# A change to a kernel

A Trainium2 kernel in raw Bass. Each change is traced through the code before it is run; then its result is given, and at the end why.

## The inputs

From the reference program:

~~~python
kernel_name = 'mk_adj_resnorm_d2_adj_r2_4db42d'
_drawn_inputs = setup_inputs
def setup_inputs(seed: int=0):
    np.random.seed(seed)
    _w = jnp.asarray
    def _rec_inputs():
        import jax
        import jax.numpy as jnp
        _gk = jax.random.key(seed)
        x = -0.0002928 + 1 * jax.random.normal(jax.random.fold_in(_gk, 1), (4096, 256), jnp.float32)
        _w = (1.0 + jnp.arange(4096, dtype=jnp.float32)) ** (-0.5)
        _w = _w / _w.mean()
        _pij = jnp.clip(0.00195312 * _w[:, None] * _w[None, :], 0.0, 1.0)
        _a = jax.random.uniform(jax.random.fold_in(_gk, 2), (4096, 4096)) < _pij
        adj = _a.astype(jnp.int32)
        return (x, adj)
    x, adj = _rec_inputs()
    def _L0_gnn_setup():
        import jax, jax.numpy as jnp
        import numpy as np
        EPS = 1e-08
        key = jax.random.key(seed)
        k1, k2, k3 = jax.random.split(key, 3)
        N, IN_DIM, OUT_DIM = (4096, 256, 256)
        h = jax.random.normal(k1, (N, IN_DIM), dtype=jnp.float32)
        adj = jax.random.randint(k2, (N, N), 0, 2, dtype=jnp.int32)
        W = jax.random.normal(k3, (OUT_DIM, IN_DIM), dtype=jnp.float32) * (1.0 / np.sqrt(IN_DIM))
        return {'h': h, 'adj': adj, 'W': W}
    _L0_gnn_all = _L0_gnn_setup()
    _L0_gnn_in = {k: v for k, v in _L0_gnn_all.items() if k in ('W',)}
    del _L0_gnn_all
    def _L1_gnn_setup():
        import jax, jax.numpy as jnp
        import numpy as np
        N, D_IN, D_OUT = (4096, 256, 256)
        key = jax.random.key(seed)
        ks = jax.random.split(key, 8)
        scale_in = 1.0 / np.sqrt(D_IN)
        scale_cat = 1.0 / np.sqrt(2 * D_OUT)
        return {'x': jax.random.normal(ks[0], (N, D_IN), dtype=jnp.float32), 'adj': jax.random.randint(ks[1], (N, N), 0, 2, dtype=jnp.int32), 'W_self': jax.random.uniform(ks[2], (D_IN, D_OUT), jnp.float32, -scale_in, scale_in), 'b_self': jax.random.uniform(ks[3], (D_OUT,), jnp.float32, -scale_in, scale_in), 'W_nb': jax.random.uniform(ks[4], (D_IN, D_OUT), jnp.float32, -scale_in, scale_in), 'b_nb': jax.random.uniform(ks[5], (D_OUT,), jnp.float32, -scale_in, scale_in), 'W_comb': jax.random.uniform(ks[6], (2 * D_OUT, D_OUT), jnp.float32, -scale_cat, scale_cat), 'b_comb': jax.random.uniform(ks[7], (D_OUT,), jnp.float32, -scale_cat, scale_cat)}
    _L1_gnn_all = _L1_gnn_setup()
    _L1_gnn_in = {k: v for k, v in _L1_gnn_all.items() if k in ('W_self', 'b_self', 'W_nb', 'b_nb', 'W_comb', 'b_comb')}
    del _L1_gnn_all
    return {'x': x, 'adj': adj, 'L0_gnn_W': _L0_gnn_in['W'], 'L1_gnn_W_self': _L1_gnn_in['W_self'], 'L1_gnn_b_self': _L1_gnn_in['b_self'], 'L1_gnn_W_nb': _L1_gnn_in['W_nb'], 'L1_gnn_b_nb': _L1_gnn_in['b_nb'], 'L1_gnn_W_comb': _L1_gnn_in['W_comb'], 'L1_gnn_b_comb': _L1_gnn_in['b_comb']}
def setup_inputs(seed=0):
    import zlib
    import numpy as np
    out = dict(_drawn_inputs(seed))
    spreads = {}
    factors = {'L1_gnn_b_self': 6.225, 'L1_gnn_b_nb': 5.271, 'L1_gnn_b_comb': 3.169}
    for name, (base, spread) in spreads.items():
        noise = np.random.default_rng([zlib.crc32(name.encode()), seed]).standard_normal(out[name].shape)
        drawn = base * np.exp(spread * noise) if base else spread * noise
        out[name] = jnp.asarray(drawn.astype(out[name].dtype))
    for name, factor in factors.items():
        out[name] = (out[name] * factor).astype(out[name].dtype)
    return out
~~~

## The kernel

This version passes the check below. Parts that the changes do not touch are left out, as marked.

~~~python
from contextlib import ExitStack
import concourse.bass as bass
from concourse import mybir
F32, F16, F8, I32, U8 = (mybir.dt.float32, mybir.dt.float16, mybir.dt.float8e4, mybir.dt.int32,
                          mybir.dt.uint8)
ALU = mybir.AluOpType
ACT = mybir.ActivationFunctionType
AX = mybir.AxisListType
P = 128
N, D = 4096, 256
KD = D // P
NB = N // P
# ... lines 13 to 24 stand in the diff
LN_EPS = 1e-5
UNIT_SCALE = 4096.0
PROB_SCALE = 4096.0
FEAT_RANGE = 16384.0
NORM_SCALE = 2048.0
EPS_MATTERS_BELOW = 0.5
def wait(engine, semaphore, value):
    if not (isinstance(value, int) and value <= 0):
        engine.wait_ge(semaphore, value)
def wait_apart(engine, semaphore, value, passed):
    wait(engine, semaphore, value)
    if not isinstance(value, int):
        engine.sem_inc(passed, 1)
def tiles_before(a):
    pairs = sum(G - 1 - k for k in range(a))
    return GB * a + STEP_TILES * pairs, GB * (a + pairs), (GB * a + STEP_TILES * pairs) // 2
class Steps:
    def __init__(self, engine, semaphore, base):
        self.engine, self.semaphore, self.base, self.count = engine, semaphore, base, 0
    def step(self, instruction):
        instruction.then_inc(self.semaphore, 1)
        self.count += 1
        return self.base + self.count
    def join(self, value):
        self.engine.wait_ge(self.semaphore, value)
def gnn_program(nc, xT, x, adjT, w0T, w_selfT, b_self, w_nbT, b_nb, w_comb, b_comb, out):
    mask_spill = nc.dram_tensor("mask_spill", [G, P, NB, GW], U8, kind="Internal").ap()
# ... lines 52 to 59 left out
    with ctx:
        def sb(name, shape, dt):
            return ctx.enter_context(nc.sbuf_tensor(name, shape, dt))
        def sem(name):
            return ctx.enter_context(nc.semaphore(name))
        big = sb("big", [P, G, GB * (AUG + D) // 2], F32)
        big16 = big[:, :, :].bitcast(F16)
        def wh_of(g):
            return big[:, g, 0:GB * D].rearrange("p (b d) -> p b d", d=D)
# ... lines 69 to 80 left out
        unit = work[:, 4 * GW:8 * GW].bitcast(F16).rearrange("p (r h b d) -> p r h b d", r=2, h=2, b=GB)
# ... lines 82 to 87 left out
        mgroup = sb("mgroup", [P, 2, NB * GW], F8)
        setup_w = mgroup[:, 0, :].bitcast(F32)
        w_selfT_sb = setup_w[:, 0:KD * D].rearrange("p (k n) -> p k n", k=KD)
        w_nbT_sb = setup_w[:, KD * D:2 * KD * D].rearrange("p (k n) -> p k n", k=KD)
        w_comb_sb = setup_w[:, 2 * KD * D:4 * KD * D].rearrange("p (k n) -> p k n", k=2 * KD)
        norm_bc = mgroup[:, 1, :].bitcast(F32)
        w0T_sb = sb("w0T_sb", [P, KD, D], F32)
        mixw = sb("mixw", [P, 2 * KD, D], F32)
        bias_col = sb("bias_col", [P, 2 * KD], F32)
        agg_rows = sb("agg_rows", [P, 2 * D], F32)
        agg = agg_rows[:, :].rearrange("p (r d) -> p r d", r=2)
        bias_wide = agg_rows[:, :].rearrange("p (k m) -> p k m", k=2 * KD)
        bias_comb = sb("bias_comb", [1, D], F32)
        bias_bc = sb("bias_bc", [P, D], F32)
        ident = sb("ident", [P, P], F32)
        ident16 = sb("ident16", [P, P], F16)
        ones = sb("ones", [P, P], F32)
# ... lines 105 to 109 left out
        nsq = sb("nsq", [P, NB], F32)
        nsq_safe = sb("nsq_safe", [P, NB], F32)
        unit_mul = sb("unit_mul", [P, NB], F32)
        rnorm = sb("rnorm", [P, NB], F32)
        norm = sb("norm", [P, NB], F32)
        norm_row = sb("norm_row", [NB, P], F32)
        adj_diag = sb("adj_diag", [P, NB], I32)
        diag_a = sb("diag_a", [P, NB], F32)
        diag_b = sb("diag_b", [P, NB], F32)
        diag_e = sb("diag_e", [P, NB], F32)
        diag_w = sb("diag_w", [P, NB], F32)
# ... lines 121 to 124 left out
        extremes = sb("extremes", [P, 2], F32)
        scale_row = sb("scale_row", [1, 4], F32)
        scales = sb("scales", [P, 2], F32)
        eps_flag = sb("eps_flag", [1, 1], I32)
# ... lines 129 to 136 left out
        ps = ctx.enter_context(nc.psum_tensor("ps", [P, 8, GW], F32))
        def wh_ps(slot, b):
            return ps[:, 2 * slot + b // 2, (b % 2) * D:(b % 2 + 1) * D]
        def unitT_ps(slot, half):
            return ps[:, 4 + 2 * half + slot, :].bitcast(F16).rearrange("p (k i) -> p k i", k=KD)
        def score_ps(tile):
            return ps[:, tile % 2, :]
        def turned_ps(u, width):
            return ps[:, 2 + u, 0:width]
# ... lines 146 to 156 stand in the diff
        xT_loaded = [sem(f"xT_loaded{i}") for i in range(4)]
        setup_loaded = sem("setup_loaded")
        diag_loaded = sem("diag_loaded")
        consts_cleared = sem("consts_cleared")
        consts_ready = sem("consts_ready")
        ones_ready = sem("ones_ready")
        wh_done = sem("wh_done")
        nsq_ready = sem("nsq_ready")
# ... lines 165 to 170 stand in the diff
        unitT_lo_ready = sem("unitT_lo_ready")
        bias_wide_ready = sem("bias_wide_ready")
        setup_done = sem("setup_done")
        setup_copied = sem("setup_copied")
        extremes_ready = sem("extremes_ready")
        extremes_turned = sem("extremes_turned")
        norms_copied = sem("norms_copied")
        norm_row_stored = sem("norm_row_stored")
        norm_bc_loaded = sem("norm_bc_loaded")
        scale_row_ready = sem("scale_row_ready")
        scales_done = sem("scales_done")
        scales_ready = sem("scales_ready")
        flag_ready = sem("flag_ready")
        diag_arg_ready = sem("diag_arg_ready")
        diag_exp_ready = sem("diag_exp_ready")
# ... lines 186 to 188 left out
        mask_stored = [sem(f"mask_stored{i}") for i in range(4)]
# ... lines 190 to 197 left out
        attn_copied = sem("attn_copied")
# ... lines 199 to 201 left out
        x1_ready = sem("x1_ready")
        x1_stored = sem("x1_stored")
        feat_hi_step = sem("feat_hi_step")
        x1_ones_ready = sem("x1_ones_ready")
        summed_ready = sem("summed_ready")
        deg_step = sem("deg_step")
        dve_step = sem("dve_step")
        damp_step = sem("damp_step")
        mgroup_loaded = [sem(f"mgroup_loaded{i}") for i in range(2)]
        xb_loaded = [sem(f"xb_loaded{i}") for i in range(GB)]
        agg_done = sem("agg_done")
        rdeg_ready = sem("rdeg_ready")
        agg_ready = sem("agg_ready")
# ... lines 215 to 223 left out
        def _(sync):
# ... lines 225 to 240 left out
            def store_direct(a, b, m, slot):
                sync.dma_start(mask_spill[a, :, bass.ds(b * GB + 2 * m, 2), :],
                               mask[:, slot, :].bitcast(U8).rearrange("p (s i) -> p s i", s=2)).then_inc(mask_stored[slot], 16)
            def store_turned(a, b, h, slot):
                sync.dma_start(mask_spill[b, :, a * GB:(a + 1) * GB, h * HW:(h + 1) * HW],
                               mask[:, slot, :].bitcast(U8).rearrange("p (s i) -> p s i", s=GB)).then_inc(mask_stored[slot], 16)
# ... lines 247 to 253 left out
            sync.wait_ge(norms_copied, 1)
            sync.dma_start(norm_row_dram[:, :], norm_row[:, :]).then_inc(norm_row_stored, 16)
# ... lines 256 to 264 left out
            def pair(a, b, last):
                u0 = tiles_before(a)[2] + 2
                for m in range(4):
# ... lines 268 to 270 left out
                        store_direct(a, b, m // 2, slot)
                    else:
                        store_turned(a, b, m // 2, slot)
                    if not last:
                        load_unit(a, b + 1, m, slot)
                    elif m < 2:
# ... lines 277 to 282 stand in the diff
                    with sync.Fori(a + 1, G - 1) as b:
                        pair(a, b, False)
                if a < G - 1:
                    pair(a, G - 1, True)
                if a:
# ... lines 288 to 298 stand in the diff
            sync.wait_ge(x1_ready, NB)
            sync.dma_start(x1_spill[G - 1], rows[:, :, :]).then_inc(x1_stored, 16)
            sync.wait_ge(x1_stored, 16 * G)
            def load_xb(ig, q):
                sync.dma_start(xres[:, q, :], x1_spill[ig, :, q, :]).then_inc(xb_loaded[q], 16)
            for q in range(GB):
                load_xb(0, q)
            def finish(ig, slot, last_pair):
                for q in range(GB):
                    wait_apart(sync, y_ready, ig * GB + q + 1, sync_passed)
                    sync.dma_start(out_v[ig * GB + q], rows[:, q, :]).then_inc(y_stored[q], 16)
                    if not (last_pair and slot == 1):
                        load_xb(ig + 1, q)
                if not last_pair:
                    load_mgroup(ig + 2, slot)
            with sync.Fori(0, NPAIR - 1) as pair:
                finish(pair * 2, 0, False)
# ... lines 316 to 321 left out
        def _(pool):
            pool.memset(ident[:, :], 0.0).then_inc(consts_cleared, 1)
            pool.memset(ident16[:, :], 0.0).then_inc(consts_cleared, 1)
            pool.memset(ones[:, :], 1.0).then_inc(ones_ready, 1)
# ... lines 326 to 328 left out
            pool.memset(minus_half[:, :], -0.5).then_inc(ones_ready, 1)
# ... lines 330 to 333 left out
            pool.wait_ge(ones_ready, 2)
            pool.dma_start(w_selfT_sb, w_selfT.rearrange("(k p) n -> p k n", p=P)).then_inc(setup_loaded, 16)
            pool.dma_start(w_nbT_sb, w_nbT.rearrange("(k p) n -> p k n", p=P)).then_inc(setup_loaded, 16)
            pool.dma_start(w_comb_sb, w_comb.rearrange("(k p) n -> p k n", p=P)).then_inc(setup_loaded, 16)
            with nc.allow_non_contiguous_dma(reason="biases as columns, the diagonal: single elements"):
                pool.dma_start(bias_col[:, 0:KD], b_self.rearrange("(k p) -> p k", p=P)).then_inc(setup_loaded, 16)
                pool.dma_start(bias_col[:, KD:2 * KD], b_nb.rearrange("(k p) -> p k", p=P)).then_inc(setup_loaded, 16)
                pool.dma_start(bias_comb[:, :], b_comb.rearrange("(a n) -> a n", a=1)).then_inc(setup_loaded, 16)
                pool.dma_start(adj_diag[:, :], adj_diag_v).then_inc(diag_loaded, 16)
            def norms(g):
                cols = slice(g * GB, (g + 1) * GB)
                pool.wait_ge(nsq_ready, g + 1)
                pool.tensor_tensor(nsq_safe[:, cols], nsq[:, cols], tiny[:, :], ALU.add).then_inc(pool_step, 1)
# ... lines 347 to 349 left out
                pool.tensor_tensor(norm[:, cols], nsq[:, cols], rnorm[:, cols], ALU.mult).then_inc(pool_step, 1)
                pool.wait_ge(pool_step, g * 3 + 3)
                pool.tensor_tensor(unit_mul[:, cols], rnorm[:, cols], unit_scale[:, :], ALU.mult).then_inc(norm_ready, 1)
            for g in range(G):
                norms(g)
            def inv_std(b, q):
                pool.wait_ge(moments_ready, b + 1)
                pool.tensor_tensor(var_eps[:, q:q + 1], meanvar[:, q, 1:2], ln_eps[:, :], ALU.add).then_inc(pool_step, 1)
                pool.wait_ge(pool_step, PHASE0_POOL + 1 + b)
                pool.tensor_tensor(rstd[:, q:q + 1], var_eps[:, q:q + 1], minus_half[:, 0:1], ALU.pow).then_inc(rstd_ready, 1)
            with pool.Fori(0, 2 * G) as ig:
                for q in range(GB):
                    inv_std(ig * GB + q, q)
        @block.scalar
        def _(act):
            def squares(g):
                act.wait_ge(wh_copied, g + 1)
                wait(act, nsq_ready, g)
                for b in range(GB):
                    ins = act.activation(rows[:, b, :], wh_of(g)[:, b, :], ACT.Square,
                                         accum_out=nsq[:, g * GB + b:g * GB + b + 1])
                ins.then_inc(nsq_ready, 1)
# ... lines 372 to 388 stand in the diff
                wait_apart(act, score_done, t + 1, act_passed)
                with act.If(eps_matters == 1):
                    wait_apart(act, score_damped, f + 1, act_passed)
                wait(act, prob_ready, t - GB + 1)
                act.activation(expo[:, r, :], score_ps(r), ACT.Exp, scale=1.0 / (UNIT_SCALE * UNIT_SCALE)).then_inc(exp_ready, 1)
            def heads(t, s):
                act.wait_ge(prob_ready, t + 1)
                wait(act, attn_done, t - GB + 1)
                act.activation(prob_hi[:, s, :], prob[:, s, :], ACT.Copy, scale=PROB_SCALE).then_inc(prob_hi_ready, 1)
            def unit_mask(u_slot, s, stored):
                wait_apart(act, mask_stored[u_slot], stored, act_passed)
                act.activation(mask[:, u_slot, :], prob[:, s:s + 2, :].rearrange("p r i -> p (r i)"), ACT.Sign,
                               saturate=False).then_inc(mask_ready, 1)
            def diagonal(a):
                t0, f0, u0 = tiles_before(a)
# ... lines 404 to 411 left out
            def pair(a, b):
                t0, f0, u0 = (first + more for first, more in zip(tiles_before(a), (GB, GB, 2)))
# ... lines 414 to 418 left out
                    if j in (2, 3):
                        exponentials(tile(j + 2), n * GB + (f0 + j), j)
                    heads(tile(j), j % GB)
                    if j % 2:
                        m = j // 2
                        unit_mask((u0 + m) % 4, (j - 1) % GB, n * 16 + 16 * ((u0 + m) // 4))
# ... lines 425 to 430 stand in the diff
                        pair(a, b)
                if a < G - 1:
                    pair(a, G - 1)
            def mean_and_transposes(b, slot):
                act.wait_ge(agg_done, b + 1)
                act.wait_ge(rdeg_ready, b + 1)
                wait(act, tr_done, b - 1)
                act.activation(agg[:, slot, :], agg_ps(slot, D), ACT.Copy, scale=rdeg[:, slot:slot + 1]).then_inc(agg_ready, 1)
                act.wait_ge(tr_done, b + 1)
                wait(act, dense_done, b - 1)
                act.activation(trT[:, slot].rearrange("p k i -> p (k i)"), tr_ps(slot), ACT.Copy).then_inc(tr_ready, 1)
            mean_and_transposes(0, 0)
            mean_and_transposes(1, 1)
            with act.Fori(1, NB // 2) as h:
                mean_and_transposes(h * 2, 0)
# ... lines 446 to 469 stand in the diff
                                                   in1=unit[:, g % 2, 0, b, :], op0=ALU.mult, op1=ALU.subtract)
                ins.then_inc(unit_ready, 1)
# ... lines 472 to 505 stand in the diff
                grp = bass.ds(g * GB, GB)
                dve.tensor_scalar(feat_hi[:, grp, 0:D], wh_of(g), scales[:, 0:1], None, ALU.mult).then_inc(feat_hi_step, 1)
                dve.wait_ge(feat_hi_step, g + 1)
# ... lines 509 to 516 stand in the diff
                    dve.wait_ge(score_done, t + 1)
                    n_i = norm_bc[:, a * GW:(a + 1) * GW]
                    n_j = norm[:, bass.ds(jb, 1)]
                    dve.tensor_scalar(damp[:, 0, :], n_i, n_j, COS_EPS, ALU.mult, ALU.add).then_inc(damp_step, 1)
                    dve.wait_ge(damp_step, f * 3 + 1)
                    dve.reciprocal(damp[:, 1, :], damp[:, 0, :]).then_inc(damp_step, 1)
                    dve.wait_ge(damp_step, f * 3 + 2)
                    dve.scalar_tensor_tensor(out=damp[:, 0, :], in0=n_i, scalar=n_j, in1=damp[:, 1, :],
                                             op0=ALU.mult, op1=ALU.mult).then_inc(damp_step, 1)
                    dve.wait_ge(damp_step, f * 3 + 3)
                    dve.tensor_tensor(score_ps(r), score_ps(r), damp[:, 0, :], ALU.mult).then_inc(score_damped, 1)
            def mask_direct(t, f, r, s, u, u_slot, loaded):
                dve.wait_ge(exp_ready, f + 1)
                dve.wait_ge(adj_loaded[u_slot], loaded)
                wait(dve, prob_hi_ready, t - GB + 1)
                wait(dve, mask_ready, u - 1)
                dve.scalar_tensor_tensor(out=prob[:, s, :], in0=adj_sb[:, u_slot, (s % 2) * GW:(s % 2 + 1) * GW], scalar=0.0,
                                         in1=expo[:, r, :], op0=ALU.is_gt, op1=ALU.mult).then_inc(prob_ready, 1)
            def mask_turned(t, s, u, u_slot, loaded):
                dve.wait_ge(score_done, t + 1)
                dve.wait_ge(adj_loaded[u_slot], loaded)
                wait(dve, prob_hi_ready, t - GB + 1)
                wait(dve, mask_ready, u - 1)
                dve.scalar_tensor_tensor(out=prob[:, s, :], in0=adj_sb[:, u_slot, (s % 2) * GW:(s % 2 + 1) * GW], scalar=0.0,
                                         in1=score_ps(s), op0=ALU.is_gt, op1=ALU.mult).then_inc(prob_ready, 1)
            def tails(t, s):
                dve.wait_ge(prob_hi_ready, t + 1)
                dve.wait_ge(prob_ready, t + 1)
                dve.scalar_tensor_tensor(out=prob_lo[:, s, :], in0=prob[:, s, :], scalar=PROB_SCALE, in1=prob_hi[:, s, :],
                                         op0=ALU.mult, op1=ALU.subtract).then_inc(prob_lo_ready, 1)
            def turned_out(a, b, h, t):
                wait_apart(dve, attn_done, t + 1, dve_passed)
                for u in range(2):
                    to = partial_of(b)[:, 2 * h + u, :]
                    if a == 0:
                        ins = dve.tensor_copy(to, turned_ps(u, D + 1))
                    else:
                        ins = dve.tensor_tensor(to, to, turned_ps(u, D + 1), ALU.add)
                    ins.then_inc(turned_copied, 1)
            def attention_out(a, t):
                dve.wait_ge(attn_done, t + 1)
                for q in range(GB):
                    dve.scalar_tensor_tensor(out=summed[:, q, 0:D + 1], in0=feat_hi[:, a * GB + q, 0:D + 1],
                                             scalar=diag_w[:, a * GB + q:a * GB + q + 1], in1=attn_ps(q, D + 1),
                                             op0=ALU.mult, op1=ALU.add).then_inc(attn_copied, 1)
# ... lines 562 to 609 left out
            def pair(a, b, first, between):
# ... lines 611 to 615 left out
                for j in range(STEP_TILES):
                    u = u0 + j // 2
                    loaded = n * 16 + 16 * (u // 4 + 1)
                    if j == 3 and not first:
# ... lines 620 to 627 left out
                        mask_turned(tile(j), j % GB, n * 4 + u, u % 4, loaded)
                    if j:
                        tails(tile(j - 1), (j - 1) % GB)
                    if between:
                        between.pop(0)()
                tails(tile(STEP_TILES - 1), GB - 1)
# ... lines 634 to 639 stand in the diff
                if a + 1 + len(unrolled) < G - 1:
                    with dve.Fori(a + 1 + len(unrolled), G - 1) as b:
                        pair(a, b, False, None)
                if a < G - 1:
                    pair(a, G - 1, a == G - 2, between)
                for piece in between:
                    piece()
                last_direct = tiles_before(a + 1)[0] - (3 if a < G - 1 else 1)
# ... lines 648 to 651 left out
            after_layer0 = chain.base + chain.count
            def invert_degree(b, slot):
                dve.wait_ge(agg_done, b + 1)
                wait(dve, agg_ready, b - 1)
                dve.tensor_scalar(deg[:, slot:slot + 1], agg_ps(slot, D + 1)[:, D:D + 1], 1.0, NORM_SCALE,
                                  ALU.max, ALU.mult).then_inc(deg_step, 1)
                dve.wait_ge(deg_step, b + 1)
                dve.reciprocal(rdeg[:, slot:slot + 1], deg[:, slot:slot + 1]).then_inc(rdeg_ready, 1)
            def dense_out(b, ig, q):
                steps = Steps(dve, dve_step, b * 2 + after_layer0)
                dve.wait_ge(dense_done, b + 1)
                dve.tensor_tensor(summed[:, q, 0:D], dense_ps(q % 2), bias_bc[:, :], ALU.add).then_inc(dense_read, 1)
                dve.wait_ge(dense_read, b + 1)
                dve.wait_ge(xb_loaded[q], (ig + 1) * 16)
                steps.join(steps.step(dve.scalar_tensor_tensor(
                    out=summed[:, q, 0:D], in0=summed[:, q, 0:D], scalar=0.0, in1=xres[:, q, :], op0=ALU.max, op1=ALU.add)))
                wait_apart(dve, dve_step, steps.step(dve.bn_stats(stats[:, q, :], summed[:, q, 0:D])), dve_passed)
                dve.bn_aggr(meanvar[:, q, :], stats[:, q, :]).then_inc(moments_ready, 1)
            def finish(b, ig, q):
                dve.wait_ge(rstd_ready, NB + b + 1)
                wait(dve, y_stored[q], ig * 16)
                dve.tensor_scalar(rows[:, q, :], summed[:, q, 0:D], meanvar[:, q, 0:1], rstd[:, q:q + 1],
                                  ALU.subtract, ALU.mult).then_inc(y_ready, 1)
            dve.wait_ge(setup_copied, 3)
# ... lines 676 to 690 left out
        def _(pe):
            def project(g):
                pe.wait_ge(xT_loaded[g % 4], 16 * (g // 4 + 1))
                wait(pe, wh_copied, g - 1)
                for b in range(GB):
                    for k in range(KD):
                        ins = pe.matmul(wh_ps(g % 2, b), xT_sb[:, g % 4, k, b * P:(b + 1) * P], w0T_sb[:, k, :],
                                        start=(k == 0), stop=(k == KD - 1))
                ins.then_inc(wh_done, 1)
            def turn_units(g):
                pe.wait_ge(unit_ready, g + 1)
                wait(pe, unitT_hi_ready, g - 1)
                wait(pe, unitT_lo_ready, g - 1)
                for half in range(2):
                    for b in range(GB):
                        for k in range(KD):
                            ins = pe.transpose(unitT_ps(g % 2, half)[:, k, b * P:(b + 1) * P],
                                               unit[:, g % 2, half, b, k * P:(k + 1) * P], ident16[:, :])
# ... lines 709 to 723 stand in the diff
                tgt = slice(a * GW, (a + 1) * GW)
                for k in range(KD):
                    pe.matmul(score_ps(j), unitT_hi[:, k, src], unitT_lo[:, k, tgt], start=(k == 0), stop=False)
# ... lines 727 to 752 stand in the diff
                wait(pe, prob_ready, t - 1)
                for s in range(2):
                    for u in range(2):
                        ins = pe.transpose(score_ps(j)[:, (2 * s + u) * P:(2 * s + u + 1) * P],
                                           expo[:, 2 * h + u, (2 * qp + s) * P:(2 * qp + s + 1) * P], ident[:, :])
                ins.then_inc(score_done, 1)
            def add_up(acc, s, cols, jb, start, stop):
                pe.matmul(acc(D + 1), prob_hi[:, s, cols], feat_hi[:, jb, 0:D + 1], start=start, stop=False)
                pe.matmul(acc(D), prob_hi[:, s, cols], feat_lo[:, jb, :], start=False, stop=False)
                return pe.matmul(acc(D + 1), prob_lo[:, s, cols], feat_hi[:, jb, 0:D + 1], start=False, stop=stop)
            def attend_direct(a, jb, t, s, start, stop):
                pe.wait_ge(prob_lo_ready, t + 1)
                for q in range(GB):
                    if start:
                        wait(pe, attn_copied, (a - 1) * GB + q + 1)
                    ins = add_up(lambda w: attn_ps(q, w), s, slice(q * P, (q + 1) * P), jb, start, stop)
                ins.then_inc(attn_done, 1)
            def attend_turned(a, t, s, qp, copied):
                pe.wait_ge(prob_lo_ready, t + 1)
                if qp == 0:
                    wait(pe, turned_copied, copied)
                for r in range(2):
                    for u in range(2):
                        ins = add_up(lambda w: turned_ps(u, w), s, slice((2 * r + u) * P, (2 * r + u + 1) * P),
                                     a * GB + 2 * qp + r, qp == 0 and r == 0, qp == 1 and r == 1)
                ins.then_inc(attn_done, 1)
# ... lines 779 to 808 left out
            def pair(a, b, last):
# ... lines 810 to 823 left out
            for a in range(G):
                diagonal(a)
                if a == 0:
                    pair(0, 1, False)
                if a < G - 2:
                    with pe.Fori(max(a + 1, 2), G - 1) as b:
                        pair(a, b, False)
                if a < G - 1:
# ... lines 832 to 857 stand in the diff
                wait(pe, tr_ready, b - 1)
                slot = q % 2
                for k in range(KD):
                    pe.transpose(tr_ps(slot)[:, k * P:(k + 1) * P], xres[:, q, k * P:(k + 1) * P], ident[:, :])
                for k in range(KD):
                    ins = pe.transpose(tr_ps(slot)[:, (KD + k) * P:(KD + k + 1) * P], agg[:, slot, k * P:(k + 1) * P], ident[:, :])
                ins.then_inc(tr_done, 1)
            def dense(b, ig, q):
                pe.wait_ge(tr_ready, b + 1)
                wait(pe, dense_read, b - 1)
                for k in range(2 * KD):
                    ins = pe.matmul(dense_ps(q % 2), trT[:, q % 2, k, :], mixw[:, k, :], start=(k == 0), stop=(k == 2 * KD - 1))
                ins.then_inc(dense_done, 1)
            def layer1_pair(pair, first):
                for half in range(2):
# ... lines 873 to 885 stand in the diff
            turn(NB - 1, G - 1, GB - 1)
            dense(NB - 1, G - 1, GB - 1)
def kernel(x, adj, L0_gnn_W, L1_gnn_W_self, L1_gnn_b_self, L1_gnn_W_nb, L1_gnn_b_nb, L1_gnn_W_comb, L1_gnn_b_comb):
    import numpy as np
    import concourse.bacc as bacc
    from concourse.bass_utils import run_bass_kernel_spmd
# ... lines 892 to 910 left out
~~~

## The check

Each version is built for the chip and then run in the instruction-level simulator with its race detector on. The run must end, and the outputs must be finite and agree with the reference within bounds. A version can fail by a data race, a semaphore race, a deadlock, NaN or inf, wrong values, a read of memory that it has not written, or a refusal by the build. The simulator fills memory that was never written with NaN and refuses most reads of bytes that still belong to an earlier tile. The race detector takes semaphore waits and drains, with what follows from them, as order. Queue order serves between TensorE's matmuls and transposes, except in the row-tile case below; on another engine it does not order a compute instruction's write after an earlier compute instruction's read, whatever the distance. It also counts as data races, when nothing orders them, two engines on one PSUM bank and 32-partition quadrant, reads included; two matmuls from different row tiles of one tiling mode into one bank and quadrant; and two Pool instructions in which different Q7 cores both read or both write the same 16 partitions, the cores being counted from each operand's start partition. A wait on an engine's compute instruction covers its earlier compute instructions. Most reads of SBUF or PSUM bytes last written under another tensor's name are refused, padding included.

## Change 1, to the kernel above

~~~diff
--- before.py
+++ after.py
@@ -13,12 +13,12 @@
 GB = 4
 G = NB // GB
 GW = GB * P
-CH = NB // GB
 NPAIR = G // 2
 HW = GW // 2
 STEP_TILES = 2 * GB
 DIRECT = {0: 0, 1: 1, 4: 2, 5: 3}
 TURNED = {2: (0, 0), 3: (0, 1), 6: (1, 0), 7: (1, 1)}
+MGROUP0_STEP = 4
 AHEAD = 3
 AUG = D + 2
 COS_EPS = 1e-8
@@ -146,11 +146,11 @@
         def attn_ps(q, width):
             return ps[:, 4 + q, 0:width]
         def agg_ps(slot, width):
-            return ps[:, 4 + slot, 0:width]
+            return ps[:, 2 + slot, 0:width]
         def tr_ps(slot):
             return ps[:, slot, :]
         def dense_ps(slot):
-            return ps[:, 2 + slot, 0:D]
+            return ps[:, 4 + slot, 0:D]
         sync_passed, act_passed, dve_passed = sem("sync_passed"), sem("act_passed"), sem("dve_passed")
         pe_passed, pool_passed = sem("pe_passed"), sem("pool_passed")
         w0_loaded = sem("w0_loaded")
@@ -165,6 +165,7 @@
         wh_copied = sem("wh_copied")
         pool_step = sem("pool_step")
         norm_ready = sem("norm_ready")
+        unit_hi_ready = sem("unit_hi_ready")
         unit_ready = sem("unit_ready")
         unitT_done = sem("unitT_done")
         unitT_hi_ready = sem("unitT_hi_ready")
@@ -277,6 +278,8 @@
                         load_direct(a + 1, a + 1, m, slot)
                     elif a + 2 < G:
                         load_unit(a + 1, a + 2, m - 2, slot)
+            def load_mgroup(ig, slot):
+                sync.dma_start(mgroup[:, slot, :].bitcast(U8), mask_spill[ig].rearrange("p b i -> p (b i)")).then_inc(mgroup_loaded[slot], 16)
             for a in range(G):
                 diagonal(a)
                 if a < G - 2:
@@ -288,11 +291,13 @@
                     sync.wait_ge(x1_ready, a * GB)
                     sync.dma_start(x1_spill[a - 1], rows[:, :, :]).then_inc(x1_stored, 16)
                 sync.dma_start(xres[:, :, :], x_v[a]).then_inc(xres_loaded, 16)
+                if a == MGROUP0_STEP:
+                    for i in range(4):
+                        sync.wait_ge(mask_stored[i], 16 * ((tiles_before(1)[2] + 3 - i) // 4))
+                    sync.wait_ge(setup_done, 1)
+                    load_mgroup(0, 0)
             for i in range(4):
-                sync.wait_ge(mask_stored[i], 16 * (G * CH * 2 // 4))
-            def load_mgroup(ig, slot):
-                sync.dma_start(mgroup[:, slot, :].bitcast(U8), mask_spill[ig].rearrange("p b i -> p (b i)")).then_inc(mgroup_loaded[slot], 16)
-            load_mgroup(0, 0)
+                sync.wait_ge(mask_stored[i], 16 * (G * NB // 2 // 4))
             sync.wait_ge(norm_bc_loaded, 16)
             sync.wait_ge(prob_ready, NB * G)
             load_mgroup(1, 1)
@@ -372,17 +377,26 @@
             def unitT_out(g):
                 act.wait_ge(unitT_done, g + 1)
                 act.activation(unitT_hi[:, :, g * GW:(g + 1) * GW], unitT_ps(g % 2, 0), ACT.Copy).then_inc(unitT_hi_ready, 1)
+            def unit_heads(g):
+                act.wait_ge(norm_ready, g + 1)
+                wait(act, unitT_done, g - 1)
+                for b in range(GB):
+                    ins = act.activation(unit[:, g % 2, 0, b, :], wh_of(g)[:, b, :], ACT.Copy,
+                                         scale=unit_mul[:, g * GB + b:g * GB + b + 1])
+                ins.then_inc(unit_hi_ready, 1)
             squares(0)
+            squares(1)
+            unit_heads(0)
+            act.wait_ge(setup_done, 1)
+            act.activation(mixw[:, 0:KD, :], ps[:, 5, :].rearrange("p (k n) -> p k n", k=KD), ACT.Copy).then_inc(setup_copied, 1)
+            act.activation(mixw[:, KD:2 * KD, :], ps[:, 7, :].rearrange("p (k n) -> p k n", k=KD), ACT.Copy).then_inc(setup_copied, 1)
+            act.activation(bias_bc[:, :], ps[:, 6, 0:D], ACT.Copy).then_inc(setup_copied, 1)
             for g in range(1, G):
-                squares(g)
+                if g + 1 < G:
+                    squares(g + 1)
+                unit_heads(g)
                 unitT_out(g - 1)
             unitT_out(G - 1)
-            act.wait_ge(setup_done, 1)
-            act.activation(mixw[:, 0:KD, :], ps[:, 2, :].rearrange("p (k n) -> p k n", k=KD), ACT.Copy).then_inc(setup_copied, 1)
-            act.activation(mixw[:, KD:2 * KD, :], ps[:, 3, :].rearrange("p (k n) -> p k n", k=KD), ACT.Copy).then_inc(setup_copied, 1)
-            act.activation(bias_bc[:, :], ps[:, 4, 0:D], ACT.Copy).then_inc(setup_copied, 1)
-            act.wait_ge(diag_arg_ready, 1)
-            act.activation(diag_e[:, :], diag_a[:, :], ACT.Exp).then_inc(diag_exp_ready, 1)
             act.wait_ge(flag_ready, 1)
             eps_matters = act.value_load(eps_flag[0:1, 0:1], min_val=0, max_val=1)
             def exponentials(t, f, r):
@@ -425,6 +439,8 @@
             for a in range(G):
                 diagonal(a)
                 if a == 0:
+                    act.wait_ge(diag_arg_ready, 1)
+                    act.activation(diag_e[:, :], diag_a[:, :], ACT.Exp).then_inc(diag_exp_ready, 1)
                     pair(0, 1)
                 if a < G - 2:
                     with act.Fori(max(a + 1, 2), G - 1) as b:
@@ -446,24 +462,19 @@
                 mean_and_transposes(h * 2 + 1, 1)
         @block.vector
         def _(dve):
-            dve.wait_ge(setup_loaded, 16 * 6)
-            dve.wait_ge(ones_ready, 2)
-            for k in range(2 * KD):
-                ins = dve.tensor_scalar(bias_wide[:, k, :], ones[:, :], bias_col[:, k:k + 1], None, ALU.mult)
-            ins.then_inc(bias_wide_ready, 1)
+            def widen_biases():
+                dve.wait_ge(setup_loaded, 16 * 6)
+                dve.wait_ge(ones_ready, 2)
+                for k in range(2 * KD):
+                    ins = dve.tensor_scalar(bias_wide[:, k, :], ones[:, :], bias_col[:, k:k + 1], None, ALU.mult)
+                ins.then_inc(bias_wide_ready, 1)
             def copy_wh(g):
                 dve.wait_ge(wh_done, g + 1)
                 dve.tensor_copy(wh_of(g).rearrange("p (a b) d -> p a (b d)", a=2),
                                 ps[:, 2 * (g % 2):2 * (g % 2) + 2, :]).then_inc(wh_copied, 1)
-            def split_units(g):
-                dve.wait_ge(norm_ready, g + 1)
+            def unit_tails(g):
+                dve.wait_ge(unit_hi_ready, g + 1)
                 dve.wait_ge(wh_copied, g + 1)
-                wait(dve, unitT_done, g - 1)
-                for b in range(GB):
-                    ins = dve.tensor_scalar(unit[:, g % 2, 0, b, :], wh_of(g)[:, b, :],
-                                            unit_mul[:, g * GB + b:g * GB + b + 1], None, ALU.mult)
-                ins.then_inc(dve_step, 1)
-                dve.wait_ge(dve_step, g + 1)
                 for b in range(GB):
                     ins = dve.scalar_tensor_tensor(out=unit[:, g % 2, 1, b, :], in0=wh_of(g)[:, b, :],
                                                    scalar=unit_mul[:, g * GB + b:g * GB + b + 1],
@@ -472,34 +483,30 @@
             def unitT_out(g):
                 dve.wait_ge(unitT_done, g + 1)
                 dve.tensor_copy(unitT_lo[:, :, g * GW:(g + 1) * GW], unitT_ps(g % 2, 1)).then_inc(unitT_lo_ready, 1)
+            chain = Steps(dve, dve_step, 0)
             copy_wh(0)
+            copy_wh(1)
+            widen_biases()
             for g in range(G):
-                if g + 1 < G:
+                if g == G - 1:
+                    dve.wait_ge(norm_ready, G)
+                    dve.reduce_max(extremes[:, 0:1], norm[:, :], AX.X)
+                    dve.tensor_reduce(extremes[:, 1:2], norm[:, :], AX.X, ALU.min).then_inc(extremes_ready, 1)
+                if 0 < g < G - 1:
                     copy_wh(g + 1)
-                split_units(g)
-                if g:
+                unit_tails(g)
+                if 0 < g < G - 1:
                     unitT_out(g - 1)
-            unitT_out(G - 1)
-            chain = Steps(dve, dve_step, G)
-            dve.reduce_max(extremes[:, 0:1], norm[:, :], AX.X)
-            dve.tensor_reduce(extremes[:, 1:2], norm[:, :], AX.X, ALU.min).then_inc(extremes_ready, 1)
-            chain.join(chain.step(dve.tensor_scalar(diag_b[:, :], nsq[:, :], COS_EPS, None, ALU.add)))
-            chain.join(chain.step(dve.reciprocal(diag_w[:, :], diag_b[:, :])))
-            dve.tensor_tensor(diag_a[:, :], nsq[:, :], diag_w[:, :], ALU.mult).then_inc(diag_arg_ready, 1)
             dve.wait_ge(extremes_turned, 1)
-            dve.tensor_copy(norm_row[:, :], ps[0:NB, 5, 2 * P:3 * P]).then_inc(norms_copied, 1)
-            dve.reduce_max(scale_row[0:1, 2:3], ps[0:1, 5, 0:P], AX.X)
-            chain.join(chain.step(dve.tensor_reduce(scale_row[0:1, 3:4], ps[0:1, 5, P:2 * P], AX.X, ALU.min)))
-            dve.tensor_scalar(eps_flag[0:1, :], scale_row[0:1, 3:4], EPS_MATTERS_BELOW, None, ALU.is_lt).then_inc(flag_ready, 1)
+            dve.reduce_max(scale_row[0:1, 2:3], ps[0:1, 2, 0:P], AX.X)
+            chain.join(chain.step(dve.tensor_reduce(scale_row[0:1, 3:4], ps[0:1, 2, P:2 * P], AX.X, ALU.min)))
             chain.join(chain.step(dve.tensor_scalar(scale_row[0:1, 1:2], scale_row[0:1, 2:3], 1e-30, 1.0 / FEAT_RANGE, ALU.max, ALU.mult)))
             dve.reciprocal(scale_row[0:1, 0:1], scale_row[0:1, 1:2]).then_inc(scale_row_ready, 1)
+            dve.tensor_scalar(eps_flag[0:1, :], scale_row[0:1, 3:4], EPS_MATTERS_BELOW, None, ALU.is_lt).then_inc(flag_ready, 1)
+            dve.tensor_copy(norm_row[:, :], ps[0:NB, 2, 2 * P:3 * P]).then_inc(norms_copied, 1)
+            unitT_out(G - 2)
             dve.wait_ge(scales_done, 1)
-            dve.tensor_copy(scales[:, :], ps[:, 5, 3 * P:3 * P + 2]).then_inc(scales_ready, 1)
-            dve.wait_ge(diag_loaded, 16)
-            chain.join(chain.step(dve.tensor_scalar(diag_b[:, :], adj_diag[:, :], 0.0, -PROB_SCALE, ALU.is_gt, ALU.mult)))
-            dve.wait_ge(diag_exp_ready, 1)
-            chain.join(chain.step(dve.scalar_tensor_tensor(out=diag_w[:, :], in0=diag_b[:, :], scalar=PROB_SCALE,
-                                                           in1=diag_e[:, :], op0=ALU.add, op1=ALU.mult)))
+            dve.tensor_copy(scales[:, :], ps[:, 2, 3 * P:3 * P + 2]).then_inc(scales_ready, 1)
             dve.memset(feat_hi[:, :, D:D + 1], 1.0)
             dve.wait_ge(scales_ready, 1)
             def split_features(g):
@@ -509,8 +516,18 @@
                 dve.scalar_tensor_tensor(out=feat_lo[:, grp, :], in0=wh_of(g), scalar=scales[:, 0:1],
                                          in1=feat_hi[:, grp, 0:D], op0=ALU.mult, op1=ALU.subtract).then_inc(feat_ready, 1)
             split_features(0)
+            unitT_out(G - 1)
             dve.wait_ge(flag_ready, 1)
             eps_matters = dve.value_load(eps_flag[0:1, 0:1], min_val=0, max_val=1)
+            def diagonal_weights():
+                chain.join(chain.step(dve.tensor_scalar(diag_b[:, :], nsq[:, :], COS_EPS, None, ALU.add)))
+                chain.join(chain.step(dve.reciprocal(diag_w[:, :], diag_b[:, :])))
+                dve.tensor_tensor(diag_a[:, :], nsq[:, :], diag_w[:, :], ALU.mult).then_inc(diag_arg_ready, 1)
+                dve.wait_ge(diag_loaded, 16)
+                chain.join(chain.step(dve.tensor_scalar(diag_b[:, :], adj_diag[:, :], 0.0, -PROB_SCALE, ALU.is_gt, ALU.mult)))
+                dve.wait_ge(diag_exp_ready, 1)
+                chain.join(chain.step(dve.scalar_tensor_tensor(out=diag_w[:, :], in0=diag_b[:, :], scalar=PROB_SCALE,
+                                                               in1=diag_e[:, :], op0=ALU.add, op1=ALU.mult)))
             def damping(a, jb, t, f, r):
                 with dve.If(eps_matters == 1):
                     dve.wait_ge(norm_bc_loaded, 16)
@@ -634,6 +651,8 @@
             between = []
             for a in range(G):
                 diagonal(a, between)
+                if a == 0:
+                    diagonal_weights()
                 unrolled = list(range(a + 1, G - 1))[:2 if a else 1]
                 for b in unrolled:
                     pair(a, b, b == a + 1, between)
@@ -709,15 +728,24 @@
                 ins.then_inc(unitT_done, 1)
             pe.wait_ge(w0_loaded, 16)
             pe.wait_ge(consts_ready, 2)
-            project(0)
-            project(1)
-            for g in range(G):
-                if g + 2 < G:
-                    project(g + 2)
+            for g in range(3):
+                project(g)
+            pe.wait_ge(setup_loaded, 16 * 6)
+            for part, w in ((0, w_selfT_sb), (1, w_nbT_sb)):
+                for h in range(KD):
+                    for k in range(KD):
+                        pe.matmul(ps[:, 5 + 2 * part, h * D:(h + 1) * D], w[:, k, h * P:(h + 1) * P],
+                                  w_comb_sb[:, part * KD + k, :], start=(k == 0), stop=(k == KD - 1))
+            pe.wait_ge(bias_wide_ready, 1)
+            for k in range(2 * KD):
+                pe.matmul(ps[:, 6, 0:D], bias_wide[:, k, :], w_comb_sb[:, k, :], start=(k == 0), stop=False)
+            pe.matmul(ps[:, 6, 0:D], ones[0:1, :], bias_comb[0:1, :], start=False, stop=True).then_inc(setup_done, 1)
+            project(3)
+            pe.wait_ge(setup_copied, 3)
+            for g in range(G - 1):
                 turn_units(g)
-            pe.wait_ge(wh_copied, G)
-            pe.wait_ge(unitT_hi_ready, G)
-            pe.wait_ge(unitT_lo_ready, G)
+                if g + 4 < G:
+                    project(g + 4)
             def direct_scores(a, jb, t, j):
                 wait(pe, prob_ready, t - 1)
                 src = bass.ds(jb * P, P)
@@ -727,26 +755,21 @@
                     pe.matmul(score_ps(j), unitT_hi[:, k, src], unitT_hi[:, k, tgt], start=False, stop=False)
                     ins = pe.matmul(score_ps(j), unitT_lo[:, k, src], unitT_hi[:, k, tgt], start=False, stop=(k == KD - 1))
                 ins.then_inc(score_done, 1)
+            pe.wait_ge(wh_copied, G)
+            pe.wait_ge(extremes_ready, 1)
+            pe.transpose(ps[0:1, 2, 0:P], extremes[:, 0:1], ident[:, :])
+            pe.transpose(ps[0:1, 2, P:2 * P], extremes[:, 1:2], ident[:, :])
+            pe.transpose(ps[0:NB, 2, 2 * P:3 * P], norm[:, :], ident[:, :]).then_inc(extremes_turned, 1)
+            turn_units(G - 1)
+            pe.wait_ge(unitT_hi_ready, 1)
+            pe.wait_ge(unitT_lo_ready, 1)
             direct_scores(0, 0, 0, 0)
+            pe.wait_ge(scale_row_ready, 1)
+            pe.matmul(ps[:, 2, 3 * P:3 * P + 2], ones[0:1, :], scale_row[0:1, 0:2], start=True, stop=True).then_inc(scales_done, 1)
             direct_scores(0, 1, 1, 1)
-            pe.wait_ge(extremes_ready, 1)
-            pe.transpose(ps[0:1, 5, 0:P], extremes[:, 0:1], ident[:, :])
-            pe.transpose(ps[0:1, 5, P:2 * P], extremes[:, 1:2], ident[:, :])
-            pe.transpose(ps[0:NB, 5, 2 * P:3 * P], norm[:, :], ident[:, :]).then_inc(extremes_turned, 1)
-            pe.wait_ge(setup_loaded, 16 * 6)
-            pe.wait_ge(bias_wide_ready, 1)
-            for part, w in ((0, w_selfT_sb), (1, w_nbT_sb)):
-                for h in range(KD):
-                    for k in range(KD):
-                        pe.matmul(ps[:, 2 + part, h * D:(h + 1) * D], w[:, k, h * P:(h + 1) * P],
-                                  w_comb_sb[:, part * KD + k, :], start=(k == 0), stop=(k == KD - 1))
-            for k in range(2 * KD):
-                pe.matmul(ps[:, 4, 0:D], bias_wide[:, k, :], w_comb_sb[:, k, :], start=(k == 0), stop=False)
-            pe.matmul(ps[:, 4, 0:D], ones[0:1, :], bias_comb[0:1, :], start=False, stop=True).then_inc(setup_done, 1)
-            pe.wait_ge(scale_row_ready, 1)
-            pe.matmul(ps[:, 5, 3 * P:3 * P + 2], ones[0:1, :], scale_row[0:1, 0:2], start=True, stop=True).then_inc(scales_done, 1)
+            pe.wait_ge(unitT_hi_ready, G)
+            pe.wait_ge(unitT_lo_ready, G)
             pe.wait_ge(scales_ready, 1)
-            pe.wait_ge(setup_copied, 3)
             pe.wait_ge(norms_copied, 1)
             def turned_scores(t, j, h, qp, f):
                 pe.wait_ge(exp_ready, f + 1)
@@ -832,26 +855,31 @@
                     pair(a, G - 1, True)
             pe.wait_ge(prob_ready, G * NB)
             pe.wait_ge(turned_copied, G * (G - 1) * 2)
-            pe.wait_ge(x1_ones_ready, G)
-            def aggregate(pair, b, ig, q, slot, first, tail):
-                if q == 0:
-                    pe.wait_ge(mgroup_loaded[slot], pair * 16 + 16)
-                if first:
-                    if b == 0:
-                        pe.wait_ge(attn_copied, NB)
-                if not (isinstance(b, int) and b < 2):
-                    wait_apart(pe, agg_ready, b - 1, pe_passed)
-                for jb in range(NB):
-                    if first and b == 0 and jb % GB == 0:
-                        pe.wait_ge(x1_ready, jb + GB)
+            def add_neighbours(slot, q, blocks, tails):
+                for jb in blocks:
                     lhsT = mgroup[:, slot, jb * GW + q * P:jb * GW + (q + 1) * P]
                     pe.matmul(agg_ps(q % 2, D + 1), lhsT, x1_hi_of(jb // GB)[:, jb % GB, 0:D + 1], start=(jb == 0), stop=False)
                     ins = pe.matmul(agg_ps(q % 2, D), lhsT, x1_lo_of(jb // GB)[:, jb % GB, :], start=False, stop=(jb == NB - 1))
-                    if jb == NB // 4 and tail is not None:
-                        turn(*tail)
-                    if jb == NB * 3 // 4 and tail is not None:
-                        dense(*tail)
-                ins.then_inc(agg_done, 1)
+                    if jb in tails:
+                        tails[jb]()
+                return ins
+            def first_blocks():
+                pe.wait_ge(mgroup_loaded[0], 16)
+                for g in range(G - 1):
+                    pe.wait_ge(x1_ready, (g + 1) * GB)
+                    pe.wait_ge(x1_ones_ready, g + 1)
+                for q in range(2):
+                    add_neighbours(0, q, range(NB - GB), {})
+                pe.wait_ge(x1_ready, NB)
+                pe.wait_ge(x1_ones_ready, G)
+                for q in range(2):
+                    add_neighbours(0, q, range(NB - GB, NB), {}).then_inc(agg_done, 1)
+                pe.wait_ge(attn_copied, NB)
+            def aggregate(pair, b, ig, q, slot, tails):
+                if q == 0:
+                    pe.wait_ge(mgroup_loaded[slot], pair * 16 + 16)
+                wait_apart(pe, agg_ready, b - 1, pe_passed)
+                add_neighbours(slot, q, range(NB), tails).then_inc(agg_done, 1)
             def turn(b, ig, q):
                 pe.wait_ge(agg_ready, b + 1)
                 pe.wait_ge(xb_loaded[q], (ig + 1) * 16)
@@ -873,13 +901,15 @@
                     ig = pair * 2 + half
                     for q in range(GB):
                         b = ig * GB + q
-                        if q:
-                            tail = (b - 1, ig, q - 1)
-                        elif first and half == 0:
-                            tail = None
-                        else:
-                            tail = (b - 1, ig - 1, GB - 1)
-                        aggregate(pair, b, ig, q, half, first, tail)
+                        before = (b - 1, ig, q - 1) if q else (b - 1, ig - 1, GB - 1)
+                        if not first or b > 2:
+                            aggregate(pair, b, ig, q, half, {NB // 4: lambda: turn(*before), NB * 3 // 4: lambda: dense(*before)})
+                        elif b == 1:
+                            first_blocks()
+                        elif b == 2:
+                            aggregate(pair, b, ig, q, half,
+                                      {NB // 8: lambda: turn(0, 0, 0), NB * 3 // 8: lambda: dense(0, 0, 0),
+                                       NB * 5 // 8: lambda: turn(1, 0, 1), NB * 7 // 8: lambda: dense(1, 0, 1)})
             layer1_pair(0, True)
             with pe.Fori(1, NPAIR) as pair:
                 layer1_pair(pair, False)
~~~

### Trace

1. The hunks, in order.
- Constants: `CH` goes and `MGROUP0_STEP = 4` comes.
- PSUM: `agg_ps` moves to banks 2-3 and `dense_ps` to banks 4-5.
- New semaphore `unit_hi_ready`.
- Sync: `load_mgroup(0, 0)` moves to a == 4, behind `mask_stored` and `setup_done`.
- ScalarE: `unit_heads` is added, the set-up copies come early from banks 5, 7 and 6, and the diagonal Exp moves after `diagonal(0)`.
- VectorE: `widen_biases` and `unit_tails` are new, the step base becomes 0, the extremes go through bank 2, the `norm_row` copy moves later, and `diagonal_weights` moves.
- TensorE: set-up matmuls come after three projections, projections run four ahead, the extremes transposes and scale broadcast use bank 2, and layer 1 starts with `first_blocks`.

2. Mask counts. `tiles_before(1)` has pairs = 7, so its third value is (4 + 56) // 2 = 30. The slots hold 8, 8, 7 and 7 stores. `(30 + 3 - i) // 4` gives 33//4 = 8, 8, 31//4 = 7 and 30//4 = 7. `mask_spill[0]` is written only in a = 0, since turned stores go to index b > a. Could a later store on the same slot fill the count? ScalarE rewrites a slot only after `wait_apart(act, mask_stored[u_slot], stored, ...)`, so stores on a slot are serial. The final count is G*NB//2//4 = 32, equal to the old 8*8*2//4.

3. The early load overwrites `mgroup[:, 0, :]`, where `setup_w` lives. Its readers are the set-up matmuls. The last one increments `setup_done`, and Sync waits for that. `norm_bc` is in slot 1, whose load still waits for `prob_ready, NB * G`.

4. Set-up banks. The matmuls write banks 5, 7 and 6 after `project(0..2)`, which use banks 0-3. `turn_units(0)` writes banks 4 and 6 only after `pe.wait_ge(setup_copied, 3)`. ScalarE reads these banks after `setup_done`. The accumulation groups in banks 5 and 7 run one after the other in queue order, and bank 6 has a single start. No conflict there.

5. Does the new prologue stall?
- VectorE copies groups 0 and 1, widens, then waits for `unit_hi_ready` 1. ScalarE reaches that after `squares(0)`, `squares(1)` and `norm_ready` 1.
- First loop trip, g = 1: VectorE runs `copy_wh(2)` (`wh_done` 3, given by `project(2)`), and ScalarE's `squares(2)` needs `wh_copied` 3. TensorE's `project(4)` needs `wh_copied` 3 as well.
- Middle trip, g = 3: `copy_wh(4)` needs `wh_done` 5, which comes after `turn_units(0)`.
- g = 6: `copy_wh(7)` needs `project(7)`, which follows `turn_units(3)`. VectorE then runs `unitT_out(5)`.
- g = 7: the reductions need `norm_ready` 8. `unit_heads(7)` needs `unitT_done` 6. `turn_units(7)` needs both `unitT_*_ready` at 6, and both reach it. The prologue moves on.

6. Reuse of `unit`. `unit_tails` lost its `unitT_done` wait. `unit_heads` has `wait(act, unitT_done, g - 1)`, and the tails wait for `unit_hi_ready`, g + 1. The order follows through ScalarE. For heads over the earlier tails' reads, `unitT_done` follows `unit_ready`, so those are also ordered.

7. Bank 2 at the extremes. TensorE waits for `wh_copied, G`, so the projection in banks 2-3 has been read. It waits for `extremes_ready` and writes three transposes at columns 0:P, P:2P and 2P:3P. The last increments `extremes_turned`, and VectorE waits for it. These reads begin in order.

8. What does VectorE then do in bank 2? In code order:
- `reduce_max(scale_row[0:1, 2:3], ps[0:1, 2, 0:P])`.
- `tensor_reduce(scale_row[0:1, 3:4], ps[0:1, 2, P:2 * P])`, joined.
- a `tensor_scalar`, joined.
- `reciprocal(...).then_inc(scale_row_ready, 1)`.
- `eps_flag`, which increments `flag_ready`.
- `tensor_copy(norm_row[:, :], ps[0:NB, 2, 2 * P:3 * P]).then_inc(norms_copied, 1)`.
The last bank 2 read among these stands after the increment of `scale_row_ready`. Before the change this copy came first, ahead of both reductions.

9. What does TensorE wait for before its next write of bank 2? After the transposes it has `turn_units(G - 1)` (`unit_ready` 8, an increment earlier on VectorE than all of step 8), `unitT_hi_ready` 1 and `unitT_lo_ready` 1, `direct_scores(0, 0, 0, 0)` with a `prob_ready` wait at a negative value, which is skipped, and `pe.wait_ge(scale_row_ready, 1)`. Then `pe.matmul(ps[:, 2, 3 * P:3 * P + 2], ...)`. `turn_units(7)` waits for `unitT_lo_ready` 6, given by `unitT_out(5)`, earlier again. `pe.wait_ge(norms_copied, 1)` comes only after `direct_scores(0, 1, 1, 1)`, behind the matmul.

10. Is the copy covered some other way? A wait on `scale_row_ready` covers the reciprocal and what is before it, not the flag and the copy after it. The copy itself waits for nothing from TensorE beyond `extremes_turned`. So the copy's read of bank 2, partitions 0-31, and the matmul's write of bank 2, partitions 0-127, are unordered both ways. The columns differ (256:384 against 384:386), but that does not help: the Trainium skill's PSUM page states that a TensorE write and a VectorE read in one bank and quadrant collide even at disjoint columns. On time they are also near each other, since the matmul is released as VectorE turns to two short instructions. This is a data race.

11. The other side of that matmul: `scales` is read after `scales_done`, and later turned scores in banks 2-3 come after `scales_ready` and `norms_copied`. Those are ordered.

12. `direct_scores(0, 1, 1, 1)` uses bank 1 and group 0 columns only, so ready values of 1 suffice. The full `G` waits precede the other tiles.

13. Diagonal weights. VectorE's `diagonal(0)` precedes `diag_arg_ready`, and ScalarE waits after its own `diagonal(0)`. The orders match. The bodies of `diagonal` are partly left out, so their details are not judged.

14. Layer 1. `first_blocks` writes banks 2 and 3 after `turned_copied` 8*7*2 = 112, which is 28 pairs times 4. `dense(0)` in bank 4 comes after `attn_copied, NB`. At b = 2 the aggregate waits for `agg_ready` 1, then runs turn and dense for 0 and 1; b = 3 handles 2. Every block gets its turn once. The two interleaved groups sit in separate banks. The code that raises `x1_ones_ready` is left out.

15. Weighing. No stall, illegal operand or wrong count appears in the printed lines. The one fault is the `norm_row` copy, moved behind `scale_row_ready` while the scale broadcast writes that same bank with no `norms_copied` wait ahead of it. No semaphore path joins the two on any schedule, so the race detector is expected to report bank 2 between VectorE's `tensor_copy` and TensorE's scale matmul.

Verdict before the run: it fails with a data race (chance of passing: 4 in 100).

### Result

The version failed with a data race.

~~~text
PsumBankConflict: PSUM bank conflict (core 0): PE WRITE(ps) and the earlier DVE READ(ps) both use PSUM bank 2, partitions 0-31, and nothing orders them: the earlier instruction is DVE instruction #58 and engine PE is only synchronized with DVE instructions through #56.
Prior Instruction I-2792 : DVE TensorCopy out=[dt.float32@norm_row_set:[[128, 32], [1, 128]]] in=[dt.float32@ps_set+1280:[[4096, 32], [1, 128]]]  update:S[norms_copied]++1
Current Instruction I-7563 :  PE Matmult wait:S[scale_row_ready]>=1 out=[dt.float32@ps_set+1408:[[4096, 128], [1, 2]]] in=[dt.float32@scale_row_set:[[4, 1], [1, 2]], dt.float32@ones_set:[[128, 1], [1, 128]]] start_tensor_calc=True stop_tensor_calc=True tile_size=(32, 128) tile_position=(0, 0)  update:S[scales_done]++1
~~~

## Trying a fix

Step 10 found this: PE's `scales_done` matmul (I-7563) writes bank 2, partitions 0-31, while DVE #58, the `norm_row` copy (I-2792), reads it; `scale_row_ready` reaches only #56. The matmul needs `norms_copied` first; moving that late wait keeps the reordered VectorE chain.

~~~diff
--- before.py
+++ after.py
@@ -766,4 +766,5 @@
             direct_scores(0, 0, 0, 0)
             pe.wait_ge(scale_row_ready, 1)
+            pe.wait_ge(norms_copied, 1)
             pe.matmul(ps[:, 2, 3 * P:3 * P + 2], ones[0:1, :], scale_row[0:1, 0:2], start=True, stop=True).then_inc(scales_done, 1)
             direct_scores(0, 1, 1, 1)
@@ -771,5 +772,4 @@
             pe.wait_ge(unitT_lo_ready, G)
             pe.wait_ge(scales_ready, 1)
-            pe.wait_ge(norms_copied, 1)
             def turned_scores(t, j, h, qp, f):
                 pe.wait_ge(exp_ready, f + 1)
~~~

The copy's own increment now stands between its read and the matmul's write. No cycle follows: VectorE reaches the copy after `extremes_turned` through its own joins alone, and waits for `scales_done` only later. Later TensorE writes stay behind the same wait. The remaining risk is a second fault in layer 1 or in the left-out lines, such as the raising of `x1_ones_ready`; the printed counts there hold. Chance of passing: 85 in 100.

The patched version passed the check.

The run confirms the cause and finds no second fault in the simulator; the patched version was not run on a chip. The patch cures the fault with one moved wait, and both ends of the wait are printed lines. It gives up the overlap of the scale matmul with `eps_flag` and the `norm_row` copy. Moving the copy back ahead of the reciprocal would also order it.

## Why change 1 failed

The deciding rule is in the check: two engines on one PSUM bank and 32-partition quadrant need order, reads included. Before the change all of this stood in bank 5, but the copy preceded the reciprocal, so the increment of `scale_row_ready` covered it.

On a chip the skill's PSUM page gives `PSUM_COLLISION`, and colliding reads mostly return wrong data. An overlap would therefore end with status 1004 and could spoil `norm_row`.

The trace in hindsight. The forecast was right, by the real cause. Steps 8 to 10 decided it, and they hold.

Step 11 is false in "later turned scores in banks 2-3": `turned_scores` writes `score_ps(j)`, banks 0-1, and it is `turned_ps` that uses banks 2-3. Step 5 is false in "First loop trip, g = 1" for VectorE, whose loop `for g in range(G)` starts at 0, without a copy; ScalarE's starts at 1. It is false there for TensorE too: `project(4)` comes on its trip g = 0, behind `turn_units(0)`.

The mask counts 8, 8, 7 and 7 and the 112 of step 14 recount correctly. Steps 13 and 14 left doubts on unseen lines: the `diagonal` bodies and the code behind `x1_ones_ready`. The pass of the patched version settles these for the simulator only.

To carry over. When a change moves a PSUM read behind a semaphore increment, or moves several small results into one bank, check that each access of another engine to that bank and quadrant, reads included, is ordered against that read by waits or drains, directly or through other engines, whatever the columns.
